# Tail of the attention pipeline: batch 59 done early, the last five batches one step ahead, tensor-engine transposes removed, and output tiles moved to other PSUM banks

A Trainium2 kernel in Tile, reviewed for correctness before it was run.

## The reference

~~~python
import numpy as np
import jax
import jax.numpy as jnp
def _softmax(x, axis=-1):
    return jax.nn.softmax(x, axis=axis)
def _gelu(x):
    return jax.nn.gelu(x, approximate=True)
def _silu(x):
    return jax.nn.silu(x)
def _sigmoid(x):
    return jax.nn.sigmoid(x)
def _layernorm(x, axis=-1, eps=1e-05):
    m = jnp.mean(x, axis=axis, keepdims=True)
    v = jnp.var(x, axis=axis, keepdims=True)
    return (x - m) / jnp.sqrt(v + eps)
def _scatter_add(tgt, idx, src, axis=0):
    return tgt.at[idx].add(src)
def _segment_sum(src, seg, n):
    return jax.ops.segment_sum(src, seg, n)
kernel_name = 'mk_cond_resid_d1_seqx_r2_bb4d94'
def setup_inputs(seed: int=0):
    np.random.seed(seed)
    _w = jnp.asarray
    def _rec_inputs():
        import jax
        import jax.numpy as jnp
        _rk = jax.random.key(seed)
        x = -0.0002928 + 1 * jax.random.normal(jax.random.fold_in(_rk, 1), (64, 128, 512), jnp.float32)
        _lenS = 128 - jax.random.randint(jax.random.fold_in(_rk, 7), (64,), 0, max(1, 128 // 4) + 1, jnp.int32)
        _lenS2 = 128 - jax.random.randint(jax.random.fold_in(_rk, 8), (64,), 0, max(1, 128 // 4) + 1, jnp.int32)
        fside_16xSxS_0 = -5.72187e-05 + 0.999849 * jax.random.normal(jax.random.fold_in(_rk, 11), (16, 128, 128), jnp.float32)
        cond_64 = -0.0265395 + 0.99382 * jax.random.normal(jax.random.fold_in(_rk, 13), (64, 64), jnp.float32)
        _validS = jnp.arange(128)[None, :] < _lenS[:, None]
        _validS2 = jnp.arange(128)[None, :] < _lenS2[:, None]
        _causal = jnp.tril(jnp.ones((128, 128), dtype=bool))
        mask_BxS_bk0 = jnp.logical_not(jnp.broadcast_to(_validS[:, :], (64, 128)))
        return (x, fside_16xSxS_0, cond_64, mask_BxS_bk0)
    x, fside_16xSxS_0, cond_64, mask_BxS_bk0 = _rec_inputs()
    def _L0_cond_setup():
        import jax, jax.numpy as jnp
        import numpy as np
        B, N, DIM, H, DH = (2, 1024, 512, 16, 64)
        INNER = H * DH
        EPS = 1e-05
        def layernorm(x, g):
            mean = jnp.mean(x, axis=-1, keepdims=True)
            var = jnp.var(x, axis=-1, keepdims=True)
            return (x - mean) * jax.lax.rsqrt(var + EPS) * g
        key = jax.random.key(seed)
        ks = jax.random.split(key, 10)
        x = jax.random.normal(ks[0], (B, N, DIM), dtype=jnp.float32)
        attn_bias = jax.random.normal(ks[1], (H, N, N), dtype=jnp.float32)
        mask = jax.random.randint(ks[2], (B, N), 0, 2).astype(bool)
        g_in = jnp.ones((DIM,), dtype=jnp.float32)
        null_attn_bias = jax.random.normal(ks[3], (H,), dtype=jnp.float32)
        null_kv = jax.random.normal(ks[4], (2, DH), dtype=jnp.float32)
        Wq = jax.random.normal(ks[5], (DIM, INNER), dtype=jnp.float32) * 0.02
        Wkv = jax.random.normal(ks[6], (DIM, 2 * DH), dtype=jnp.float32) * 0.02
        Wo = jax.random.normal(ks[7], (INNER, DIM), dtype=jnp.float32) * 0.02
        g_out = jnp.ones((DIM,), dtype=jnp.float32)
        return {'x': x, 'attn_bias': attn_bias, 'mask': mask, 'g_in': g_in, 'null_attn_bias': null_attn_bias, 'null_kv': null_kv, 'Wq': Wq, 'Wkv': Wkv, 'Wo': Wo, 'g_out': g_out}
    _L0_cond_all = _L0_cond_setup()
    _L0_cond_in = {k: v for k, v in _L0_cond_all.items() if k in ('g_in', 'null_attn_bias', 'Wq', 'Wkv', 'Wo', 'g_out')}
    del _L0_cond_all
    return {'x': x, 'fside_16xSxS_0': fside_16xSxS_0, 'cond_64': cond_64, 'mask_BxS_bk0': mask_BxS_bk0, 'L0_cond_g_in': _L0_cond_in['g_in'], 'L0_cond_null_attn_bias': _L0_cond_in['null_attn_bias'], 'L0_cond_Wq': _L0_cond_in['Wq'], 'L0_cond_Wkv': _L0_cond_in['Wkv'], 'L0_cond_Wo': _L0_cond_in['Wo'], 'L0_cond_g_out': _L0_cond_in['g_out']}
def reference(x, fside_16xSxS_0, cond_64, mask_BxS_bk0, L0_cond_g_in, L0_cond_null_attn_bias, L0_cond_Wq, L0_cond_Wkv, L0_cond_Wo, L0_cond_g_out):
    import jax
    import jax.numpy as jnp
    def _L0_cond_ref(x, attn_bias, mask, g_in, null_attn_bias, null_kv, Wq, Wkv, Wo, g_out):
        import jax, jax.numpy as jnp
        import numpy as np
        B, N, DIM, H, DH = (2, 1024, 512, 16, 64)
        INNER = H * DH
        EPS = 1e-05
        def layernorm(x, g):
            mean = jnp.mean(x, axis=-1, keepdims=True)
            var = jnp.var(x, axis=-1, keepdims=True)
            return (x - mean) * jax.lax.rsqrt(var + EPS) * g
        b, n, _ = x.shape
        scale = DH ** (-0.5)
        xn = layernorm(x, g_in)
        q = (xn @ Wq).reshape(b, n, H, DH).transpose(0, 2, 1, 3) * scale
        kv = xn @ Wkv
        k, v = (kv[..., :DH], kv[..., DH:])
        nk = jnp.broadcast_to(null_kv[0], (b, 1, DH))
        nv = jnp.broadcast_to(null_kv[1], (b, 1, DH))
        k = jnp.concatenate([nk, k], axis=1)
        v = jnp.concatenate([nv, v], axis=1)
        sim = jnp.einsum('bhid,bjd->bhij', q, k)
        null_col = jnp.broadcast_to(null_attn_bias[:, None, None], (H, n, 1))
        bias = jnp.concatenate([null_col, attn_bias], axis=-1)
        sim = sim + bias
        neg = -jnp.finfo(sim.dtype).max
        j = n + 1
        causal_mask = jnp.triu(jnp.ones((n, j), dtype=bool), k=j - n + 1)
        sim = jnp.where(causal_mask, neg, sim)
        mask_p = jnp.pad(mask, ((0, 0), (1, 0)), constant_values=True)
        sim = jnp.where(mask_p[:, None, None, :], sim, neg)
        attn = jax.nn.softmax(sim, axis=-1)
        out = jnp.einsum('bhij,bjd->bhid', attn, v)
        out = out.transpose(0, 2, 1, 3).reshape(b, n, INNER)
        out = out @ Wo
        return layernorm(out, g_out)
    x = x + _L0_cond_ref(x, fside_16xSxS_0, mask_BxS_bk0, L0_cond_g_in, L0_cond_null_attn_bias, cond_64, L0_cond_Wq, L0_cond_Wkv, L0_cond_Wo, L0_cond_g_out)
    return x
_drawn_inputs = setup_inputs
def setup_inputs(seed=0):
    import zlib
    import numpy as np
    out = dict(_drawn_inputs(seed))
    spreads = {'L0_cond_g_in': (1.0, 0.2), 'L0_cond_g_out': (1.0, 0.2)}
    factors = {}
    for name, (base, spread) in spreads.items():
        noise = np.random.default_rng([zlib.crc32(name.encode()), seed]).standard_normal(out[name].shape)
        drawn = base * np.exp(spread * noise) if base else spread * noise
        out[name] = jnp.asarray(drawn.astype(out[name].dtype))
    for name, factor in factors.items():
        out[name] = (out[name] * factor).astype(out[name].dtype)
    return out
~~~

## The kernel before

This version passed the check below.

~~~python
from contextlib import ExitStack
import concourse.bass as bass
import concourse.tile as tile
from concourse import mybir
from concourse.masks import make_identity
from concourse._compat import with_exitstack
FP = mybir.dt.float32
U8 = mybir.dt.uint8
AF = mybir.ActivationFunctionType
ALU = mybir.AluOpType
AX = mybir.AxisListType
PSUM = bass.MemoryType.PSUM
@with_exitstack
def kernel_body(
    ctx: ExitStack,
    tc: tile.TileContext,
    x: bass.AP,
    attn_bias: bass.AP,
    cond: bass.AP,
    mask: bass.AP,
    g_in: bass.AP,
    null_bias: bass.AP,
    w_q: bass.AP,
    w_kv: bass.AP,
    w_o: bass.AP,
    g_out: bass.AP,
    out: bass.AP,
):
    nc = tc.nc
    B, N, DIM = x.shape
    H = attn_bias.shape[0]
    DH = w_kv.shape[1] // 2
    P = 128
    KC = DIM // P
    NC = H // 2
    HC = NC // 2
    GB = 4
    NG = B // GB
    TOK = GB * N
    KVN = 2 * DH + H
    Q = 32
    NQ = P // Q
    NF = NC // 2
    R8 = 2 * NF
    NL = DH
    ROW = 1 + NL + N + 1
    LK, UK = slice(1, 1 + NL), slice(1 + NL, 1 + NL + N)
    assert NQ == GB and NQ == KC
    EPS = 1e-5
    NEG = -1.0e38
    XB = 3
    assert N == P and DH == 64 and TOK == 512
    ctx.enter_context(tc.manual_schedule())
    const = ctx.enter_context(tc.tile_pool(name="const", bufs=1))
    ps_s = ctx.enter_context(tc.tile_pool(name="ps_s", bufs=1, space=PSUM))
    ps_q = ctx.enter_context(tc.tile_pool(name="ps_q", bufs=1, space=PSUM))
    ps_y = ctx.enter_context(tc.tile_pool(name="ps_y", bufs=1, space=PSUM))
    ps_w = ctx.enter_context(tc.tile_pool(name="ps_w", bufs=2, space=PSUM))
    xp = ctx.enter_context(tc.tile_pool(name="xp", bufs=XB))
    rp = ctx.enter_context(tc.tile_pool(name="rp", bufs=2))
    xs, res, m8s = {}, {}, {}
    def load_x(m):
        g, t = divmod(m, GB)
        xs[m] = xp.tile([P, DIM], FP, tag="x", name=f"x_{m}")
        if g < 2:
            nc.sync.dma_start(out=xs[m], in_=x[m])
        else:
            nc.sync.dma_start(
                out=xs[m], in_=x[g * GB : (g + 1) * GB, t * Q : (t + 1) * Q, :]
            )
    def load_res(b):
        res[b] = rp.tile([P, DIM], FP, tag="res", name=f"res_{b}")
        nc.sync.dma_start(out=res[b], in_=x[b])
    gp = ctx.enter_context(tc.tile_pool(name="gp", bufs=2))
    def loads_late(n):
        if 1 <= n and not plain(n - 1):
            load_res(n - 1)
        if 0 <= n and plain(n):
            load_res(n)
        for m in (n + 13, n + 14):
            if m < B and (m > 2 * GB + 2) == (m == n + 14):
                load_x(m)
    def load_mask(g):
        m8s[g] = gp.tile([P, TOK], U8, tag="m8", name=f"m8_{g}")
        nc.sync.dma_start(
            out=m8s[g],
            in_=mask[g * GB : (g + 1) * GB].rearrange("b n -> (b n)").partition_broadcast(P),
        )
    wq = const.tile([P, KC, H * DH], FP, name="wq")
    gin = const.tile([P, KC], FP, name="gin")
    gin8 = const.tile([P, KC], FP, name="gin8")
    wkv = const.tile([P, KC, KVN], FP, name="wkv")
    nkb = const.tile([P, DH], FP, name="nkb")
    nvb = const.tile([P, DH], FP, name="nvb")
    nv2 = const.tile([P, 1], FP, name="nv2")
    nbh = const.tile([P, H], FP, name="nbh")
    biasp = const.tile([P, R8, NL + N], FP, name="biasp")
    wo = const.tile([P, NC, DIM], FP, name="wo")
    gob = const.tile([P, DIM], FP, name="gob")
    wq_r = w_q.rearrange("(kc p) f -> p kc f", p=P)
    for m in range(XB):
        load_x(m)
    xs[XB] = rp.tile([P, DIM], FP, tag="res", name=f"x_{XB}")
    nc.sync.dma_start(out=xs[XB], in_=x[XB])
    nc.scalar.dma_start(out=gin, in_=g_in.rearrange("(kc p) -> p kc", p=P))
    for kc in (2, 0):
        nc.scalar.dma_start(out=wq[:, kc, :], in_=wq_r[:, kc, :])
    for kc in (3, 1):
        nc.sync.dma_start(out=wq[:, kc, :], in_=wq_r[:, kc, :])
    nc.sync.dma_start(out=nkb, in_=cond[0].partition_broadcast(P))
    nc.sync.dma_start(
        out=wkv[:, :, 0 : 2 * DH], in_=w_kv.rearrange("(kc p) f -> p kc f", p=P)
    )
    def load_second():
        nc.sync.dma_start(out=nbh, in_=null_bias.partition_broadcast(P))
        nc.sync.dma_start(out=nvb, in_=cond[1].partition_broadcast(P))
        load_mask(0)
        for m in (4, 5, 6):
            load_x(m)
        load_bias(1)
        for r in range(2):
            nc.sync.dma_start(
                out=nv2[r * DH : (r + 1) * DH, :], in_=cond[1].unsqueeze(1)
            )
    def load_bias(u):
        rows = slice(u * DH, (u + 1) * DH)
        bias_r = attn_bias.rearrange("(u f r) i j -> u r i f j", u=2, r=2)[u]
        for r in range(2):
            rf = slice(r * NF, (r + 1) * NF)
            nc.sync.dma_start(out=biasp[rows, rf, 0:NL], in_=bias_r[r, 0:DH, :, 0:NL])
            nc.sync.dma_start(out=biasp[rows, rf, NL:], in_=bias_r[r, DH:N])
    def causal(u):
        rows = slice(0, P if u else DH)
        for keys, base in ((slice(0, NL), -DH * u), (slice(NL, NL + N), DH - DH * u)):
            nc.gpsimd.affine_select(
                biasp[rows, :, keys],
                biasp[rows, :, keys],
                pattern=[[0, R8], [-1, keys.stop - keys.start]],
                compare_op=ALU.is_ge,
                fill=NEG,
                base=base,
                channel_multiplier=1,
            )
    def load_late():
        nc.sync.dma_start(out=wo, in_=w_o.rearrange("(c p) e -> p c e", p=P))
        nc.sync.dma_start(out=gob, in_=g_out.partition_broadcast(P))
    ident = const.tile([P, P], FP, name="ident")
    make_identity(nc, ident)
    nhalf = const.tile([P, 1], FP, name="nhalf")
    nc.gpsimd.memset(nhalf, -0.5)
    nc.gpsimd.memset(biasp[0:DH], 0.0)
    warm = const.tile([P, 1], FP, name="warm")
    nc.scalar.activation(warm, nhalf, AF.Exp)
    aTb = const.tile([P, 6, R8, Q], FP, name="aTb")
    vnb = const.tile([P, DH + H], FP, name="vnb")
    sp = ctx.enter_context(tc.tile_pool(name="sp", bufs=2))
    bp = ctx.enter_context(tc.tile_pool(name="bp", bufs=2))
    hp = ctx.enter_context(tc.tile_pool(name="hp", bufs=2))
    small = ctx.enter_context(tc.tile_pool(name="small", bufs=4))
    dp = ctx.enter_context(tc.tile_pool(name="dp", bufs=2, space=bass.MemoryType.DRAM))
    xT, qT, kT, vs, nv, mneg = {}, {}, {}, {}, {}, {}
    stats = {}
    def norm_stats(m):
        st = small.tile([P, 6], FP, tag="st", name=f"st_{m}")
        nc.vector.bn_stats(st, xs[m])
        mv = small.tile([P, 2], FP, tag="mv", name=f"mv_{m}")
        nc.vector.bn_aggr(mv, st)
        rstd = small.tile([P, 1], FP, tag="rstd", name=f"rstd_{m}")
        nc.vector.tensor_scalar(rstd, mv[:, 1:2], EPS, None, ALU.add)
        nc.gpsimd.tensor_tensor(rstd, rstd, nhalf, ALU.pow)
        stats[m] = mv, rstd
    def norm_apply(m):
        mv, rstd = stats.pop(m)
        xm = xs[m]
        if m < GB:
            nc.vector.tensor_scalar(
                xm, xm, mv[:, 0:1], rstd, ALU.subtract, ALU.mult
            )
        else:
            nmr = small.tile([P, 1], FP, tag="nmr", name=f"nmr_{m}")
            nc.vector.tensor_scalar(nmr, mv[:, 0:1], rstd, -1.0, ALU.mult, ALU.mult)
            nc.scalar.activation(xm, xm, AF.Identity, bias=nmr, scale=rstd)
    def norm_T(m):
        g, t = divmod(m, GB)
        if t == 0:
            xT[g] = gp.tile([P, GB, KC, N], FP, tag="xT", name=f"xT_{g}")
        xh = xs.pop(m)
        pt = ps_w.tile([P, KC, P], FP, tag="w", name=f"pxT_{m}")
        for kc in range(KC):
            nc.tensor.transpose(pt[:, kc, :], xh[:, kc * P : (kc + 1) * P], ident)
        nc.scalar.copy(xT[g][:, t], pt)
    xbs = {}
    def tokens_T(m):
        g, t = divmod(m, GB)
        if t == 0:
            xbs[g] = hp.tile([P, NQ, KC, NQ, Q], FP, tag="xb", name=f"xb_{g}", bufs=1)
        nc.vector.transpose(
            xbs[g][:, :, :, t, :].rearrange("p j c q -> p c j q"),
            xs.pop(m).rearrange("p (c j k) -> p c j k", c=KC, k=Q),
        )
    xds = {}
    def tokens_out(g):
        xds[g] = dp.tile([P, NQ, KC * NQ * Q], FP, tag="xd", name=f"xd_{g}")
        nc.sync.dma_start(
            out=xds[g], in_=xbs.pop(g).rearrange("p j c t q -> p j (c t q)")
        )
    def tokens_in(g):
        xT[g] = gp.tile([P, GB, KC, N], FP, tag="xT", name=f"xT_{g}")
        xd = xds.pop(g).rearrange("(i p) j e -> j p i e", p=Q)
        for j in range(NQ):
            nc.sync.dma_start(
                out=xT[g][j * Q : (j + 1) * Q].rearrange("p i c n -> p i (c n)"),
                in_=xd[j],
            )
    ktok = {}
    def kv_mm(m, pkv=None):
        g, t = divmod(m, GB)
        if pkv is None:
            pkv = ps_w.tile([P, KVN], FP, tag="w", name=f"pkv_{m}")
        for kc in range(KC):
            nc.tensor.matmul(
                pkv,
                xT[g][:, t, kc, :],
                wkv[:, kc, :],
                start=(kc == 0),
                stop=(kc == KC - 1),
            )
        return pkv
    def kv_out(m, pkv):
        g, t = divmod(m, GB)
        k = bp.tile([P, 2, DH], FP, tag="ktok", name=f"ktok_{m}")
        nc.vector.tensor_copy(k, pkv[:, 0:DH].unsqueeze(1).broadcast_to([P, 2, DH]))
        ktok[m] = k
        if t == 0:
            vs[g] = hp.tile([P, GB, DH + H], FP, tag="vs", name=f"vs_{g}", bufs=3)
        nc.vector.tensor_tensor(vs[g][:, t, :], pkv[:, DH:], vnb, ALU.add)
    def nulls_move(g, ts):
        if ts.start == 0:
            nv[g] = hp.tile([P, GB, DH + H], FP, tag="nv", name=f"nv_{g}")
        lo, hi = slice(0, DH), slice(DH, P)
        n1, n0 = slice(DH, DH + R8), slice(DH + R8, DH + H)
        nc.scalar.copy(nv[g][lo, ts, n1], vs[g][lo, ts, n0])
        nc.scalar.copy(nv[g][hi, ts, n0], vs[g][hi, ts, n1])
        nc.sync.dma_start(
            out=nv[g][hi, ts, 0 : DH + R8], in_=vs[g][lo, ts, 0 : DH + R8]
        )
        nc.sync.dma_start(out=nv[g][lo, ts, n0], in_=vs[g][hi, ts, n0])
    def k_T(m, pk=None):
        if pk is None:
            pk = ps_w.tile([P, N], FP, tag="w", name=f"pkT_{m}")
        nc.tensor.transpose(pk, ktok.pop(m).rearrange("p r d -> p (r d)"), ident)
        return pk
    def kT_out(m, pk):
        kT[m] = hp.tile([P, N], FP, tag="kT", name=f"kT_{m}", bufs=6)
        nc.vector.tensor_copy(kT[m], pk)
    HK, HT, HF = KC // 2, TOK // 2, H * DH // 2
    lo_k, hi_k = slice(0, HK), slice(HK, KC)
    lo_t, hi_t = slice(0, HT), slice(HT, TOK)
    wS = const.tile([P, 3, HK, HF], FP, name="wS")
    a11, a12 = wq[:, lo_k, 0:HF], wq[:, hi_k, 0:HF]
    a21, a22 = wq[:, lo_k, HF:], wq[:, hi_k, HF:]
    s1, s2, s4 = (wS[:, i] for i in range(3))
    s3 = a21
    xS, prod, kept = {}, {}, {}
    def q_tile(g):
        qT[g] = gp.tile([P, NF, GB, 2, 2, DH], FP, tag="qT", name=f"qT_{g}")
    def q_part(g, c, lo=0, hi=GB):
        return qT[g][:, c % NF, lo:hi, :, c // NF, :]
    def q_plain(g, c):
        if c == 0:
            q_tile(g)
        pq = ps_q.tile([P, TOK], FP, tag="ac"[c % 2], name=f"pq_{g}_{c}")
        for kc in (2, 0, 3, 1):
            nc.tensor.matmul(
                pq,
                wq[:, kc, c * P : (c + 1) * P],
                xT[g][:, :, kc, :],
                start=(kc == 2),
                stop=(kc == 1),
            )
        nc.scalar.copy(
            q_part(g, c), pq.rearrange("p (t h i) -> p t h i", t=GB, h=2)
        )
    def weight_sums():
        nc.vector.tensor_tensor(s1, a21, a22, ALU.add)
        nc.vector.tensor_tensor(s2, s1, a11, ALU.subtract)
        nc.vector.tensor_tensor(s4, a12, s2, ALU.subtract)
    def weight_sum_3():
        nc.gpsimd.tensor_tensor(s3, a11, a21, ALU.subtract)
    def token_sum(g, k):
        xS[g, k] = gp.tile([P, GB // 2, HK, N], FP, tag=f"xS{k}", name=f"xS{k}_{g}", bufs=1)
        lo, hi = xT[g][:, 0 : GB // 2], xT[g][:, GB // 2 :]
        b11, b12 = lo[:, :, lo_k], hi[:, :, lo_k]
        b21, b22 = lo[:, :, hi_k], hi[:, :, hi_k]
        p, m = {
            1: (b12, b11),
            2: (b22, xS.get((g, 1))),
            3: (b22, b12),
            4: (b21, xS.get((g, 2))),
        }[k]
        nc.gpsimd.tensor_tensor(xS[g, k], p, m, ALU.subtract)
    def product(g, f, k, pool, tag, start=True):
        if start:
            prod[tag] = pool.tile([P, HT], FP, tag=tag, name=f"p{tag}_{g}_{f}_{k}")
        lo, hi = xT[g][:, 0 : GB // 2], xT[g][:, GB // 2 :]
        t1, t2, t3, t4 = (xS.get((g, i)) for i in range(1, 5))
        w, t = {
            1: (a11, lo[:, :, lo_k]),
            2: (a12, lo[:, :, hi_k]),
            3: (s4, hi[:, :, hi_k]),
            4: (a22, t4),
            5: (s1, t1),
            6: (s2, t2),
            7: (s3, t3),
        }[k]
        for kc in range(HK):
            nc.tensor.matmul(
                prod[tag],
                w[:, kc, f * P : (f + 1) * P],
                t[:, :, kc, :],
                start=(start and kc == 0),
                stop=(kc == HK - 1),
                skip_group_check=not start,
            )
    def keep(tag, name):
        kept[name] = bp.tile([P, HT], FP, tag=f"k{name}", name=f"k{name}", bufs=1)
        nc.scalar.copy(kept[name], prod[tag])
    def q_out(g, c, toks, tag, name=None):
        lo = toks.start // N
        o = q_part(g, c, lo, lo + 2)
        p = prod[tag].rearrange("p (t h i) -> p t h i", t=2, h=2)
        if name is None:
            nc.scalar.copy(o, p)
        else:
            k = kept.pop(name).rearrange("p (t h i) -> p t h i", t=2, h=2)
            nc.vector.tensor_tensor(o, p, k, ALU.add)
    S, nmax, rsum = {}, {}, {}
    def mask_neg(g):
        mneg[g] = gp.tile([P, GB, NL + N], FP, tag="mneg", name=f"mneg_{g}", bufs=1)
        m8 = m8s.pop(g).rearrange("p (t j) -> p t j", t=GB)
        for keys, m in ((slice(0, NL), m8[:, :, 0:NL]), (slice(NL, NL + N), m8)):
            nc.vector.tensor_scalar(
                mneg[g][:, :, keys], m, 0.0, NEG, ALU.is_equal, ALU.mult
            )
    def bias_add(b):
        g, t = divmod(b, GB)
        S[b] = sp.tile([P, R8, ROW], FP, tag="s", name=f"s_{b}")
        nc.gpsimd.tensor_tensor(
            S[b][:, :, 1 : ROW - 1],
            biasp,
            mneg[g][:, t].unsqueeze(1).broadcast_to([P, R8, NL + N]),
            ALU.add,
        )
    def null_copy(b):
        g, t = divmod(b, GB)
        nc.gpsimd.tensor_copy(
            S[b][:, :, 0 : ROW : ROW - 1],
            nv[g][:, t, DH:].rearrange("p (k e) -> p e k", k=2),
        )
    KEYS = LK, UK
    WITH_NULL = slice(0, 1 + NL), slice(1 + NL, ROW)
    def scores(b, hf):
        g, t = divmod(b, GB)
        nk = N if hf == 1 else NL
        ps = ps_s.tile([P, 2, NF, N], FP, tag="s", name=f"ps_{b}_{hf}")
        pv = ps.rearrange("p r f j -> p r (f j)")[:, :, 0 : NF * nk].rearrange(
            "p r (f j) -> p r f j", f=NF
        )
        for f in range(NF):
            if hf == 1:
                for r in range(2):
                    rows = slice(r * DH, (r + 1) * DH)
                    nc.tensor.matmul(
                        pv[:, r, f, :],
                        qT[g][rows, f, t, 1].rearrange("p u i -> p (u i)"),
                        kT[b][rows, :],
                        start=True,
                        stop=True,
                    )
            else:
                for r in range(2):
                    rows = slice(r * DH, (r + 1) * DH)
                    for u in range(2):
                        nc.tensor.matmul(
                            pv[u * DH : (u + 1) * DH, r, f, :],
                            qT[g][rows, f, t, 0, u],
                            kT[b][rows, 0:NL],
                            start=True,
                            stop=True,
                        )
        pss[b, hf] = pv
    pss = {}
    def scores_add(b, hf):
        sv = S[b][:, :, KEYS[hf]].rearrange("p (r f) j -> p r f j", r=2)
        nc.vector.tensor_tensor(sv, pss.pop((b, hf)), sv, ALU.add)
    def scores_max(b, hf):
        if hf == 0:
            nmax[b] = small.tile([P, 2, R8], FP, tag="nmax", name=f"nmax_{b}")
        nc.vector.tensor_reduce(
            nmax[b][:, hf], S[b][:, :, WITH_NULL[hf]], AX.X, ALU.max, negate=True
        )
    def exps(b, hf, lo=0, hi=R8):
        if hf == 0 and lo == 0:
            rsum[b] = small.tile([P, 2, R8], FP, tag="rsum", name=f"rsum_{b}")
        for k in range(lo, hi):
            row = S[b][:, k, WITH_NULL[hf]]
            nc.scalar.activation(
                row,
                row,
                AF.Exp,
                bias=nmax[b][:, hf, k : k + 1],
                accum_out=rsum[b][:, hf, k : k + 1],
            )
    def exps_half(b, hf):
        exps(b, hf)
        rinv(b, hf)
        scale(b, hf)
    rinvs = {}
    def rinv(b, hf):
        rinvs[b, hf] = small.tile([P, R8], FP, tag="rinv", name=f"rinv_{b}_{hf}")
        nc.vector.reciprocal(rinvs[b, hf], rsum[b][:, hf])
    def scale(b, hf):
        sv = S[b][:, :, KEYS[hf]]
        nc.gpsimd.tensor_tensor(
            sv,
            sv,
            rinvs.pop((b, hf)).unsqueeze(2).broadcast_to([P, R8, sv.shape[2]]),
            ALU.mult,
        )
    oT, ys = {}, {}
    sbs = {}
    B2 = B - 8
    aTbs = [aTb]
    def second_aTb():
        aTb2 = hp.tile([P, 6, R8, Q], FP, tag="xb", name="aTb2", bufs=1)
        nc.gpsimd.memset(aTb2, 0.0)
        aTbs.append(aTb2)
    def aT_of(b):
        return aTbs[b % 2 if b >= B2 else 0]
    def blocks_T(b):
        sb = hp.tile([P, 6, R8, Q], FP, tag="sb", name=f"sb_{b}", bufs=1)
        nc.vector.transpose(
            sb.rearrange("p j e q -> p e j q"),
            S[b][:, :, 1 : ROW - 1].rearrange("p e (j k) -> p e j k", k=Q),
        )
        sbs[b] = sb
    def blocks_move(b):
        sb = sbs.pop(b)
        for u in range(2):
            for i in range(2):
                src = slice((2 * u + i) * Q, (2 * u + i + 1) * Q)
                for j in range(3 + i):
                    dst = slice(j * Q, (j + 1) * Q)
                    jL = j - 2 * u
                    jU, iU = 2 + j, 2 + 2 * u + i
                    if 0 <= jL <= i:
                        js, is_ = slice(jL, jU + 1, jU - jL), slice(i, iU + 1, iU - i)
                    else:
                        js, is_ = slice(jU, jU + 1), slice(iU, iU + 1)
                    nc.sync.dma_start(
                        out=aT_of(b)[dst, is_].rearrange("p s e q -> p s (e q)"),
                        in_=sb[src, js].rearrange("p s e q -> p s (e q)"),
                    )
    def attn_T_pe(b):
        for r in range(2):
            rf = slice(r * NF, (r + 1) * NF)
            pt = ps_q.tile([P, NF, N], FP, tag="ac"[r], name=f"paT_{b}_{r}")
            for f in range(NF):
                nc.tensor.transpose(pt[:, f, :], S[b][:, r * NF + f, UK], ident)
            to = aT_of(b)[:, 2:, rf, :].rearrange("p s f q -> p f s q")
            pt = pt.rearrange("p f (s q) -> p f s q", q=Q)
            if r == 0:
                nc.vector.tensor_copy(to, pt)
            else:
                nc.scalar.copy(to, pt)
        pt = ps_q.tile([P, R8, DH], FP, tag="a", name=f"paL_{b}")
        for k in range(R8):
            for u in range(2):
                rows = slice(u * DH, (u + 1) * DH)
                nc.tensor.matmul(
                    pt[rows, k, :],
                    S[b][rows, k, LK],
                    ident[rows, rows],
                    start=True,
                    stop=True,
                )
        nc.vector.tensor_copy(
            aT_of(b)[:, 0:2].rearrange("p s e q -> p e s q"),
            pt.rearrange("p e (s q) -> p e s q", q=Q),
        )
    def values(b):
        g, t = divmod(b, GB)
        oT[b] = bp.tile([P, NC, N], FP, tag="oT", name=f"oT_{b}")
        po = [
            ps_w.tile([P, 2, 2, NF, Q], FP, tag="w", name=f"po_{b}_{u}")
            for u in range(2)
        ]
        lo, hi = slice(0, DH), slice(DH, P)
        parts = [
            (0, 0, lo, vs[g][lo, t, 0:DH], slice(0, 2)),
            (1, 0, hi, nv[g][hi, t, 0:DH], slice(0, 2)),
            (0, 1, slice(0, P), vs[g][:, t, 0:DH], slice(2, 4)),
            (1, 1, slice(0, P), vs[g][:, t, 0:DH], slice(4, 6)),
        ]
        for u, half, rows, vals, slots in parts:
            for r in range(2):
                nc.tensor.matmul(
                    po[u][r * DH : (r + 1) * DH, half],
                    vals,
                    aT_of(b)[rows, slots, r * NF : (r + 1) * NF],
                    start=True,
                    stop=True,
                )
        for u in range(2):
            nc.scalar.activation(
                oT[b][:, u * NF : (u + 1) * NF, :].rearrange(
                    "p f (s q) -> p s f q", q=Q
                ),
                po[u].rearrange("p h i f q -> p (h i) f q"),
                AF.Identity,
                bias=nv2,
            )
    def out_mm(b):
        py = ps_w.tile([P, DIM], FP, tag="w", name=f"py_{b}")
        for c in range(NC):
            nc.tensor.matmul(
                py, oT[b][:, c, :], wo[:, c, :], start=(c == 0), stop=(c == NC - 1)
            )
        ys[b] = py
    HE = DIM // 2
    P_LAST = B - 7
    lo_e, hi_e = slice(0, HE), slice(HE, DIM)
    lo_c, hi_c = slice(0, HC), slice(HC, NC)
    wT = const.tile([P, 4, HC, HE], FP, name="wT")
    e11, e12 = wo[:, lo_c, lo_e], wo[:, lo_c, hi_e]
    e21, e22 = wo[:, hi_c, lo_e], wo[:, hi_c, hi_e]
    yS = {}
    def paired(p):
        return 1 <= p <= P_LAST and p % 2 == 1
    def plain(b):
        return not (paired(b) or paired(b - 1))
    def out_weight_sum(k):
        p, m = ((e12, e11), (e22, wT[:, 0]), (e22, e12), (e21, wT[:, 1]))[k]
        nc.gpsimd.tensor_tensor(wT[:, k], p, m, ALU.subtract)
    def out_sums(p):
        yS[p] = bp.tile([P, HC, N], FP, tag="yS", name=f"yS_{p}", bufs=1)
        h11, h12 = oT[p][:, lo_c], oT[p][:, hi_c]
        h21, h22 = oT[p + 1][:, lo_c], oT[p + 1][:, hi_c]
        nc.gpsimd.tensor_tensor(yS[p], h21, h22, ALU.add)
        nc.gpsimd.tensor_tensor(h21, h11, h21, ALU.subtract)
        nc.gpsimd.tensor_tensor(h11, yS[p], h11, ALU.subtract)
        nc.gpsimd.tensor_tensor(h12, h12, h11, ALU.subtract)
    def out_product(p, k, pool, tag, start=True):
        key = "y" + tag
        if start:
            prod[key] = pool.tile([P, HE], FP, tag=tag, name=f"py{tag}_{p}_{k}")
        a, b = oT[p], oT[p + 1] if p + 1 in oT else None
        h, w = {
            1: lambda: (a[:, lo_c], e11),
            2: lambda: (a[:, hi_c], e21),
            3: lambda: (a[:, hi_c], e22),
            4: lambda: (b[:, hi_c], wT[:, 3]),
            5: lambda: (yS[p], wT[:, 0]),
            6: lambda: (a[:, lo_c], wT[:, 1]),
            7: lambda: (b[:, lo_c], wT[:, 2]),
        }[k]()
        for c in range(HC):
            nc.tensor.matmul(
                prod[key],
                h[:, c, :],
                w[:, c, :],
                start=(start and c == 0),
                stop=(c == HC - 1),
                skip_group_check=not start,
            )
    def out_keep(tag, name, slot):
        kept[name] = bp.tile([P, HE], FP, tag=f"k{slot}", name=f"k{name}", bufs=1)
        if name == "yu2":
            nc.vector.tensor_copy(kept[name], prod["y" + tag])
        else:
            nc.scalar.copy(kept[name], prod["y" + tag])
    def out_part(b, e, tag, name=None):
        if b not in ys:
            ys[b] = hp.tile([P, DIM], FP, tag="y", name=f"y_{b}", bufs=3)
        o = ys[b][:, lo_e if e == 0 else hi_e]
        if name is None:
            nc.scalar.copy(o, prod["y" + tag])
        else:
            nc.vector.tensor_tensor(o, prod["y" + tag], kept.pop(name), ALU.add)
    yn = {}
    def pair_stats(b):
        st = small.tile([P, 6], FP, tag="st", name=f"sto_{b}")
        nc.vector.bn_stats(st, ys[b])
        mv = small.tile([P, 2], FP, tag="mvo", name=f"mvo_{b}")
        nc.vector.bn_aggr(mv, st)
        rstd = small.tile([P, 1], FP, tag="rstdo", name=f"rstdo_{b}")
        nc.vector.tensor_scalar(rstd, mv[:, 1:2], EPS, None, ALU.add)
        yn[b] = mv, rstd
    def pair_pow(b):
        nc.gpsimd.tensor_tensor(yn[b][1], yn[b][1], nhalf, ALU.pow)
    def pair_norm(b):
        mv, rstd = yn.pop(b)
        nmr = small.tile([P, 1], FP, tag="nmro", name=f"nmro_{b}")
        nc.vector.tensor_scalar(nmr, mv[:, 0:1], rstd, -1.0, ALU.mult, ALU.mult)
        yn[b] = ps_y.tile([P, DIM], FP, tag="Y", name=f"yn_{b}")
        nc.scalar.activation(yn[b], ys[b], AF.Identity, bias=nmr, scale=rstd)
    def pair_residual(b):
        z = yn.pop(b)
        nc.vector.tensor_tensor(z, z, gob, ALU.mult)
        nc.vector.tensor_tensor(ys[b], z, res.pop(b), ALU.add)
    def out_stats(b):
        st = small.tile([P, 6], FP, tag="st", name=f"sto_{b}")
        nc.vector.bn_stats(st, ys[b])
        mv = small.tile([P, 2], FP, tag="mvo", name=f"mvo_{b}")
        nc.vector.bn_aggr(mv, st)
        rstd = small.tile([P, 1], FP, tag="rstdo", name=f"rstdo_{b}")
        nc.vector.tensor_scalar(rstd, mv[:, 1:2], EPS, None, ALU.add)
        nc.gpsimd.tensor_tensor(rstd, rstd, nhalf, ALU.pow)
        y = hp.tile([P, DIM], FP, tag="y", name=f"y_{b}", bufs=3)
        nc.vector.scalar_tensor_tensor(
            y, ys.pop(b), mv[:, 0:1], gob, ALU.subtract, ALU.mult
        )
        if b == B - 1:
            nc.vector.scalar_tensor_tensor(y, y, rstd, res.pop(b), ALU.mult, ALU.add)
        else:
            yr[b] = y, rstd
        ys[b] = y
    yr = {}
    def residual(b):
        y, rstd = yr.pop(b)
        nc.scalar.activation(y, y, AF.Copy, scale=rstd)
        nc.gpsimd.tensor_tensor(y, y, res.pop(b), ALU.add)
    def store(b):
        nc.sync.dma_start(out=out[b], in_=ys.pop(b))
    def weights_q(kc):
        if kc < 2:
            nc.vector.tensor_scalar(
                wq[:, kc, :], wq[:, kc, :], gin8[:, kc : kc + 1], None, ALU.mult
            )
        else:
            nc.scalar.activation(
                wq[:, kc, :], wq[:, kc, :], AF.Copy, scale=gin8[:, kc : kc + 1]
            )
    prods = {}
    def null_order(out, heads):
        for u in range(2):
            nc.vector.tensor_copy(
                out[:, (1 - u) * R8 : (2 - u) * R8].rearrange("p (r f) -> p r f", r=2),
                heads[:, u * R8 : (u + 1) * R8].rearrange("p (f r) -> p r f", r=2),
            )
    def weights_kv_prod(kc):
        prods[kc] = sp.tile([P, H, DH], FP, tag="s", name=f"prod_{kc}")
        nc.gpsimd.tensor_tensor(
            prods[kc],
            wq[:, kc, :].rearrange("p (h d) -> p h d", d=DH),
            nkb.unsqueeze(1).broadcast_to([P, H, DH]),
            ALU.mult,
        )
    def weights_kv(kc):
        nc.vector.tensor_scalar(
            wkv[:, kc, 0 : 2 * DH], wkv[:, kc, 0 : 2 * DH], gin[:, kc : kc + 1], None, ALU.mult
        )
        nq = small.tile([P, H], FP, tag="nq", name=f"nq_{kc}")
        nc.vector.tensor_reduce(nq, prods.pop(kc), AX.X, ALU.add)
        null_order(wkv[:, kc, 2 * DH :], nq)
    def step(n):
        def ok(b, end=B):
            return 0 <= b < end
        qg, part = divmod(n + 6, GB)
        mkv, mk, mb = n + 6, n + 5, n + 11
        mns = [m for m in (n + 10, n + 12) if ok(m) and (m >= 2 * GB) == (m == n + 12)]
        q, f = ok(qg, NG), part
        last_g, last_f = divmod(n + 5, GB)
        fast, last = q and qg > 0, 0 < last_g < NG
        p12, p4, p5673 = n - 1, n - 3, n - 2
        first, third, second = paired(p12), paired(p4), paired(p5673)
        one = ok(n - 1) and plain(n - 1)
        fill = n <= 0
        soft = ok(n + 1) and not fill
        if part == 0 and ok(qg + 1, NG) and n + 6 >= 0:
            load_mask(qg + 1)
        if second:
            out_sums(p5673)
        elif ok(n + 2) and n >= 0:
            bias_add(n + 2)
            null_copy(n + 2)
        if third:
            pair_pow(p4)
        for m in mns:
            norm_stats(m)
        if fast and f == 0 and fill:
            for k in range(1, 5):
                token_sum(qg, k)
            if n == -2:
                weight_sum_3()
        if n == -4:
            bias_add(0)
            bias_add(1)
        if ok(n + 2) and n < 0:
            null_copy(n + 2)
        if third:
            out_product(p4, 4, ps_y, "X", start=False)
        if one:
            out_mm(n - 1)
            out_stats(n - 1)
        if fast:
            if f == 0:
                q_tile(qg)
            if n % 2:
                product(qg, f, 2, ps_w, "w")
        if last:
            product(last_g, last_f, 4, ps_q, "a", start=False)
        if soft:
            exps(n + 1, 0, 0, 4)
        if third:
            out_part(p4 + 1, 0, "X")
        if last:
            q_out(last_g, HC + last_f, lo_t, "a")
            product(last_g, last_f, 3, ps_q, "c", start=False)
            q_out(last_g, last_f, hi_t, "c", "u2")
        if third:
            pair_stats(p4 + 1)
        if 2 * GB <= mb < B:
            tokens_T(mb)
            if (mb + 1) % GB == 0:
                tokens_out(mb // GB)
        if (n + 7) % GB == 0 and 2 <= (n + 7) // GB < NG:
            tokens_in((n + 7) // GB)
        if soft:
            exps(n + 1, 0, 4)
            rinv(n + 1, 0)
            scale(n + 1, 0)
        if third:
            pair_pow(p4 + 1)
        if fast and f == 0 and not fill:
            for k in range(1, 3):
                token_sum(qg, k)
        if second and ok(n + 2):
            bias_add(n + 2)
            null_copy(n + 2)
        if ok(n + 1) and fill:
            exps_half(n + 1, 0)
        if part == 3 and ok(n + 3):
            nulls_move((n + 3) // GB, slice(0, GB - 1))
        if part == 0 and ok(n + 2):
            nulls_move((n + 2) // GB, slice(GB - 1, GB))
        if first:
            out_product(p12, 1, ps_y, "X")
        if fast and n % 2 == 0:
            product(qg, f, 2, ps_w, "w")
        elif q and not fast:
            q_plain(qg, 2 * f)
        if soft:
            exps(n + 1, 1, 0, 2)
        if third:
            pair_norm(p4)
            pair_residual(p4)
        if second:
            out_product(p5673, 5, ps_y, "Y")
            out_keep("Y", "yp5", "u3")
        if first:
            out_keep("X", "yp1", "p1")
            out_product(p12, 2, ps_w, "w")
            out_part(p12, 0, "w", "yp1")
        if soft:
            exps(n + 1, 1, 2, 4)
        if soft and not second:
            exps(n + 1, 1, 4, 6)
        if fast:
            product(qg, f, 1, ps_q, "a")
            keep("a", "p1")
            q_out(qg, f, lo_t, "w", "p1")
        if soft and not second:
            exps(n + 1, 1, 6)
            rinv(n + 1, 1)
            scale(n + 1, 1)
        if third:
            pair_norm(p4 + 1)
        if second:
            out_product(p5673, 6, ps_y, "X", start=False)
            out_keep("X", "yu2", "yu2")
        if soft and second:
            exps(n + 1, 1, 4)
            rinv(n + 1, 1)
            scale(n + 1, 1)
        for m in mns:
            norm_apply(m)
        if fast and f == 0 and not fill:
            for k in range(3, 5):
                token_sum(qg, k)
        if fast:
            product(qg, f, 5, ps_q, "c")
        if second:
            out_product(p5673, 7, ps_y, "X", start=False)
            out_part(p5673 + 1, 1, "X", "yp5")
            out_product(p5673, 3, ps_y, "Y", start=False)
            if part == 3 and q:
                mask_neg(qg)
            out_part(p5673, 1, "Y", "yu2")
        if ok(n + 1) and fill:
            exps(n + 1, 1)
        if one:
            residual(n - 1)
        if ok(n + 2):
            scores(n + 2, 0)
            scores_add(n + 2, 0)
            if ok(n + 1) and fill:
                rinv(n + 1, 1)
                scale(n + 1, 1)
        if third:
            pair_residual(p4 + 1)
        if soft and n + 1 < B - 2:
            blocks_T(n + 1)
        if ok(n + 2):
            scores_max(n + 2, 0)
        if n == B - 2:
            attn_T_pe(n)
        if ok(n):
            values(n)
        elif fast:
            product(qg, f, 6, ps_q, "a", start=False)
            keep("a", "u2")
        if n + 1 in sbs:
            blocks_move(n + 1)
        if ok(n + 2):
            scores(n + 2, 1)
            scores_add(n + 2, 1)
            scores_max(n + 2, 1)
        if fast and ok(n):
            product(qg, f, 6, ps_q, "a", start=False)
            keep("a", "u2")
        elif q and not fast:
            q_plain(qg, 2 * f + 1)
        if n + 10 < 2 * GB:
            norm_T(n + 10)
        if ok(mkv) and mkv >= GB - 1:
            pk = ps_w.tile([P, KVN + N], FP, tag="w", name=f"pk_{mkv}")
            k_T(mk, pk[:, KVN:])
            kv_mm(mkv, pk[:, 0:KVN])
        if one:
            store(n - 1)
        if third:
            store(p4)
            store(p4 + 1)
        loads_late(n)
        if fast:
            product(qg, f, 7, ps_q, "a", start=False)
            keep("a", "u3")
            q_out(qg, HC + f, hi_t, "c", "u3")
        if second:
            pair_stats(p5673)
        if ok(mkv) and mkv >= GB - 1:
            kT_out(mk, pk[:, KVN:])
            kv_out(mkv, pk[:, 0:KVN])
        if ok(mk) and not ok(mkv):
            kT_out(mk, k_T(mk))
        if ok(n + 1) and fill:
            blocks_T(n + 1)
            blocks_move(n + 1)
        if 0 <= n < 4:
            out_weight_sum(n)
        if n == B2 - 2:
            second_aTb()
        if n == -4:
            for m in range(GB - 1):
                kv_out(m, kv_mm(m))
                if m:
                    kT_out(m - 1, k_T(m - 1))
        if part == 3 and 0 < qg < NG and not second:
            mask_neg(qg)
    def keep_busy(k):
        pb = ps_s.tile([P, P], FP, tag="s", name="busy")
        for _ in range(k):
            nc.tensor.matmul(pb, ident, ident, start=True, stop=True)
    nc.vector.tensor_scalar(gin8, gin, DH**-0.5, None, ALU.mult)
    norm_stats(0)
    norm_stats(1)
    norm_apply(0)
    norm_T(0)
    norm_stats(2)
    norm_apply(1)
    norm_T(1)
    norm_stats(3)
    norm_apply(2)
    norm_T(2)
    keep_busy(8)
    norm_apply(3)
    norm_T(3)
    keep_busy(10)
    load_second()
    weights_q(2)
    weights_q(0)
    weights_q(3)
    weights_q(1)
    nc.gpsimd.memset(aTb, 0.0)
    for kc in range(2):
        weights_kv_prod(kc)
    nc.vector.tensor_scalar(vnb[:, 0:DH], nvb, -1.0, None, ALU.mult)
    null_order(vnb[:, DH:], nbh)
    causal(1)
    load_bias(0)
    for n in range(-6, B - 1):
        step(n)
        if n == -6:
            for kc in range(2):
                weights_kv(kc)
            for kc in range(2, KC):
                weights_kv_prod(kc)
            load_late()
        if n == -5:
            for kc in range(2, KC):
                weights_kv(kc)
            causal(0)
            mask_neg(0)
            weight_sums()
    load_res(B - 1)
    attn_T_pe(B - 1)
    values(B - 1)
    out_mm(B - 2)
    out_stats(B - 2)
    residual(B - 2)
    store(B - 2)
    out_mm(B - 1)
    out_stats(B - 1)
    store(B - 1)
_INS = [
    "x",
    "fside_16xSxS_0",
    "cond_64",
    "mask_BxS_bk0",
    "L0_cond_g_in",
    "L0_cond_null_attn_bias",
    "L0_cond_Wq",
    "L0_cond_Wkv",
    "L0_cond_Wo",
    "L0_cond_g_out",
]
_OUTS = [((64, 128, 512), "float32")]
def kernel(**inputs):
    import numpy as _np
    import concourse.bacc as _bacc
    import concourse.tile as _tile
    from concourse import mybir as _mybir
    from concourse.bass_utils import run_bass_kernel_spmd as _run
    nc = _bacc.Bacc("TRN2", target_bir_lowering=False, num_devices=1)
    arrays, args = {}, []
    for name in _INS:
        a = _np.ascontiguousarray(inputs[name])
        arrays[f"in_{name}_dram"] = a
        args.append(nc.dram_tensor(f"in_{name}_dram", a.shape, _mybir.dt.from_np(a.dtype), kind="ExternalInput").ap())
    for i, (shape, dtype) in enumerate(_OUTS):
        dt = _mybir.dt.from_np(_np.dtype(dtype))
        args.append(nc.dram_tensor(f"out_{i}_dram", shape, dt, kind="ExternalOutput").ap())
    with _tile.TileContext(nc) as tc:
        kernel_body(tc, *args)
    r = _run(nc, [arrays], core_ids=[0])
    got = tuple(r.results[0][f"out_{i}_dram"] for i in range(len(_OUTS)))
    return got[0]
~~~

## The change

The last batches had little left to overlap with, and the final two went through a separate tensor-engine transpose path. The change slips batch 59 in early at steps 56 to 58, keeping its scores in a freed `xT` slot. Batches 60 to 63 then run one step sooner, so every batch uses the block-transpose and DMA path, with a second staging tile in a freed `qT` slot. The tail's output projections go to idle PSUM banks (`c`, `X`, `Y`), and their statistics move later in the step so that they do not delay the softmax.

~~~diff
--- before.py
+++ after.py
@@ -341,11 +341,15 @@
         for keys, m in ((slice(0, NL), m8[:, :, 0:NL]), (slice(NL, NL + N), m8)):
             nc.vector.tensor_scalar(
                 mneg[g][:, :, keys], m, 0.0, NEG, ALU.is_equal, ALU.mult
             )
+    B3 = B - 6
     def bias_add(b):
         g, t = divmod(b, GB)
-        S[b] = sp.tile([P, R8, ROW], FP, tag="s", name=f"s_{b}")
+        if b == B3 + 1:
+            S[b] = gp.tile([P, R8, ROW], FP, tag="xT", name=f"s_{b}")
+        else:
+            S[b] = sp.tile([P, R8, ROW], FP, tag="s", name=f"s_{b}")
         nc.gpsimd.tensor_tensor(
             S[b][:, :, 1 : ROW - 1],
             biasp,
             mneg[g][:, t].unsqueeze(1).broadcast_to([P, R8, NL + N]),
@@ -428,8 +432,9 @@
             ALU.mult,
         )
     oT, ys = {}, {}
     sbs = {}
+    sb2 = []
     B2 = B - 8
     aTbs = [aTb]
     def second_aTb():
         aTb2 = hp.tile([P, 6, R8, Q], FP, tag="xb", name="aTb2", bufs=1)
@@ -437,9 +442,14 @@
         aTbs.append(aTb2)
     def aT_of(b):
         return aTbs[b % 2 if b >= B2 else 0]
     def blocks_T(b):
-        sb = hp.tile([P, 6, R8, Q], FP, tag="sb", name=f"sb_{b}", bufs=1)
+        if b > B3 and b % 2:
+            if not sb2:
+                sb2.append(gp.tile([P, 6, R8, Q], FP, tag="qT", name="sb2"))
+            sb = sb2[0]
+        else:
+            sb = hp.tile([P, 6, R8, Q], FP, tag="sb", name=f"sb_{b}", bufs=1)
         nc.vector.transpose(
             sb.rearrange("p j e q -> p e j q"),
             S[b][:, :, 1 : ROW - 1].rearrange("p e (j k) -> p e j k", k=Q),
         )
@@ -460,35 +470,8 @@
                     nc.sync.dma_start(
                         out=aT_of(b)[dst, is_].rearrange("p s e q -> p s (e q)"),
                         in_=sb[src, js].rearrange("p s e q -> p s (e q)"),
                     )
-    def attn_T_pe(b):
-        for r in range(2):
-            rf = slice(r * NF, (r + 1) * NF)
-            pt = ps_q.tile([P, NF, N], FP, tag="ac"[r], name=f"paT_{b}_{r}")
-            for f in range(NF):
-                nc.tensor.transpose(pt[:, f, :], S[b][:, r * NF + f, UK], ident)
-            to = aT_of(b)[:, 2:, rf, :].rearrange("p s f q -> p f s q")
-            pt = pt.rearrange("p f (s q) -> p f s q", q=Q)
-            if r == 0:
-                nc.vector.tensor_copy(to, pt)
-            else:
-                nc.scalar.copy(to, pt)
-        pt = ps_q.tile([P, R8, DH], FP, tag="a", name=f"paL_{b}")
-        for k in range(R8):
-            for u in range(2):
-                rows = slice(u * DH, (u + 1) * DH)
-                nc.tensor.matmul(
-                    pt[rows, k, :],
-                    S[b][rows, k, LK],
-                    ident[rows, rows],
-                    start=True,
-                    stop=True,
-                )
-        nc.vector.tensor_copy(
-            aT_of(b)[:, 0:2].rearrange("p s e q -> p e s q"),
-            pt.rearrange("p e (s q) -> p e s q", q=Q),
-        )
     def values(b):
         g, t = divmod(b, GB)
         oT[b] = bp.tile([P, NC, N], FP, tag="oT", name=f"oT_{b}")
         po = [
@@ -520,9 +503,12 @@
                 AF.Identity,
                 bias=nv2,
             )
     def out_mm(b):
-        py = ps_w.tile([P, DIM], FP, tag="w", name=f"py_{b}")
+        pool, tag = ps_w, "w"
+        if b > P_LAST:
+            pool, tag = (ps_q, "c") if b == P_LAST + 2 else (ps_y, "XY"[b % 2])
+        py = pool.tile([P, DIM], FP, tag=tag, name=f"py_{b}")
         for c in range(NC):
             nc.tensor.matmul(
                 py, oT[b][:, c, :], wo[:, c, :], start=(c == 0), stop=(c == NC - 1)
             )
@@ -675,16 +661,18 @@
         p12, p4, p5673 = n - 1, n - 3, n - 2
         first, third, second = paired(p12), paired(p4), paired(p5673)
         one = ok(n - 1) and plain(n - 1)
         fill = n <= 0
-        soft = ok(n + 1) and not fill
+        eb = n + 1 if n < B3 else n + 2
+        nb = n + 2 if n < B3 - 1 else n + 3
+        soft = ok(eb) and not fill
         if part == 0 and ok(qg + 1, NG) and n + 6 >= 0:
             load_mask(qg + 1)
         if second:
             out_sums(p5673)
-        elif ok(n + 2) and n >= 0:
-            bias_add(n + 2)
-            null_copy(n + 2)
+        elif ok(nb) and n >= 0:
+            bias_add(nb)
+            null_copy(nb)
         if third:
             pair_pow(p4)
         for m in mns:
             norm_stats(m)
@@ -695,24 +683,25 @@
                 weight_sum_3()
         if n == -4:
             bias_add(0)
             bias_add(1)
-        if ok(n + 2) and n < 0:
-            null_copy(n + 2)
+        if ok(nb) and n < 0:
+            null_copy(nb)
         if third:
             out_product(p4, 4, ps_y, "X", start=False)
         if one:
             out_mm(n - 1)
-            out_stats(n - 1)
+            if n == 1:
+                out_stats(0)
         if fast:
             if f == 0:
                 q_tile(qg)
             if n % 2:
                 product(qg, f, 2, ps_w, "w")
         if last:
             product(last_g, last_f, 4, ps_q, "a", start=False)
         if soft:
-            exps(n + 1, 0, 0, 4)
+            exps(eb, 0, 0, 4)
         if third:
             out_part(p4 + 1, 0, "X")
         if last:
             q_out(last_g, HC + last_f, lo_t, "a")
@@ -726,23 +715,25 @@
                 tokens_out(mb // GB)
         if (n + 7) % GB == 0 and 2 <= (n + 7) // GB < NG:
             tokens_in((n + 7) // GB)
         if soft:
-            exps(n + 1, 0, 4)
-            rinv(n + 1, 0)
-            scale(n + 1, 0)
+            exps(eb, 0, 4)
+            rinv(eb, 0)
+            scale(eb, 0)
         if third:
             pair_pow(p4 + 1)
         if fast and f == 0 and not fill:
             for k in range(1, 3):
                 token_sum(qg, k)
-        if second and ok(n + 2):
-            bias_add(n + 2)
-            null_copy(n + 2)
+        if part == 3 and ok(n + 3):
+            nulls_move((n + 3) // GB, slice(0, GB - 1))
+        if n == B3 - 1:
+            mask_neg(qg)
+        if second and ok(nb):
+            bias_add(nb)
+            null_copy(nb)
         if ok(n + 1) and fill:
             exps_half(n + 1, 0)
-        if part == 3 and ok(n + 3):
-            nulls_move((n + 3) // GB, slice(0, GB - 1))
         if part == 0 and ok(n + 2):
             nulls_move((n + 2) // GB, slice(GB - 1, GB))
         if first:
             out_product(p12, 1, ps_y, "X")
@@ -750,9 +741,9 @@
             product(qg, f, 2, ps_w, "w")
         elif q and not fast:
             q_plain(qg, 2 * f)
         if soft:
-            exps(n + 1, 1, 0, 2)
+            exps(eb, 1, 0, 2)
         if third:
             pair_norm(p4)
             pair_residual(p4)
         if second:
@@ -762,28 +753,28 @@
             out_keep("X", "yp1", "p1")
             out_product(p12, 2, ps_w, "w")
             out_part(p12, 0, "w", "yp1")
         if soft:
-            exps(n + 1, 1, 2, 4)
+            exps(eb, 1, 2, 4)
         if soft and not second:
-            exps(n + 1, 1, 4, 6)
+            exps(eb, 1, 4, 6)
         if fast:
             product(qg, f, 1, ps_q, "a")
             keep("a", "p1")
             q_out(qg, f, lo_t, "w", "p1")
         if soft and not second:
-            exps(n + 1, 1, 6)
-            rinv(n + 1, 1)
-            scale(n + 1, 1)
+            exps(eb, 1, 6)
+            rinv(eb, 1)
+            scale(eb, 1)
         if third:
             pair_norm(p4 + 1)
         if second:
             out_product(p5673, 6, ps_y, "X", start=False)
             out_keep("X", "yu2", "yu2")
         if soft and second:
-            exps(n + 1, 1, 4)
-            rinv(n + 1, 1)
-            scale(n + 1, 1)
+            exps(eb, 1, 4)
+            rinv(eb, 1)
+            scale(eb, 1)
         for m in mns:
             norm_apply(m)
         if fast and f == 0 and not fill:
             for k in range(3, 5):
@@ -793,40 +784,51 @@
         if second:
             out_product(p5673, 7, ps_y, "X", start=False)
             out_part(p5673 + 1, 1, "X", "yp5")
             out_product(p5673, 3, ps_y, "Y", start=False)
-            if part == 3 and q:
+            if part == 3 and q and n < B3 - 1:
                 mask_neg(qg)
             out_part(p5673, 1, "Y", "yu2")
         if ok(n + 1) and fill:
             exps(n + 1, 1)
-        if one:
-            residual(n - 1)
-        if ok(n + 2):
-            scores(n + 2, 0)
-            scores_add(n + 2, 0)
+        if one and n == 1:
+            residual(0)
+        if n == B3 - 1:
+            exps_half(B3 + 1, 0)
+            exps(B3 + 1, 1, 0, 3)
+        if n == B3:
+            blocks_T(B3 + 1)
+            blocks_move(B3 + 1)
+        if ok(nb):
+            scores(nb, 0)
+            scores_add(nb, 0)
             if ok(n + 1) and fill:
                 rinv(n + 1, 1)
                 scale(n + 1, 1)
         if third:
             pair_residual(p4 + 1)
-        if soft and n + 1 < B - 2:
-            blocks_T(n + 1)
-        if ok(n + 2):
-            scores_max(n + 2, 0)
-        if n == B - 2:
-            attn_T_pe(n)
+        if soft:
+            blocks_T(eb)
+        if ok(nb):
+            scores_max(nb, 0)
+        if one and n > 1:
+            out_stats(n - 1)
+            residual(n - 1)
         if ok(n):
             values(n)
         elif fast:
             product(qg, f, 6, ps_q, "a", start=False)
             keep("a", "u2")
-        if n + 1 in sbs:
-            blocks_move(n + 1)
-        if ok(n + 2):
-            scores(n + 2, 1)
-            scores_add(n + 2, 1)
-            scores_max(n + 2, 1)
+        if eb in sbs:
+            blocks_move(eb)
+        if n == B3 - 1:
+            exps(B3 + 1, 1, 3)
+            rinv(B3 + 1, 1)
+            scale(B3 + 1, 1)
+        if ok(nb):
+            scores(nb, 1)
+            scores_add(nb, 1)
+            scores_max(nb, 1)
         if fast and ok(n):
             product(qg, f, 6, ps_q, "a", start=False)
             keep("a", "u2")
         elif q and not fast:
@@ -856,8 +858,15 @@
             kT_out(mk, k_T(mk))
         if ok(n + 1) and fill:
             blocks_T(n + 1)
             blocks_move(n + 1)
+        if n == B3 - 2:
+            bias_add(B3 + 1)
+            null_copy(B3 + 1)
+            for hf in range(2):
+                scores(B3 + 1, hf)
+                scores_add(B3 + 1, hf)
+                scores_max(B3 + 1, hf)
         if 0 <= n < 4:
             out_weight_sum(n)
         if n == B2 - 2:
             second_aTb()
@@ -913,9 +922,8 @@
             causal(0)
             mask_neg(0)
             weight_sums()
     load_res(B - 1)
-    attn_T_pe(B - 1)
     values(B - 1)
     out_mm(B - 2)
     out_stats(B - 2)
     residual(B - 2)
~~~

## The check

The check is the build for the chip, then a run in the instruction-level simulator with its race detector on. The run must end, and the outputs must be finite and agree with the reference within bounds. The ways it can end:

A. it passes
B. a data race: two accesses to the same memory (SBUF, PSUM or DRAM) that nothing orders, a PSUM bank conflict among them
C. a semaphore race: a wait that different increments can meet, or an increment or clear that is not ordered with a wait and can change what the wait sees
D. deadlock or hang: instructions wait on each other for ever, whether the build finds the cycle, the simulator stops, or the run times out
E. NaN or inf turns up in an output or on the way
F. wrong values: finite, but they differ from the reference by more than the check allows
G. a read of memory that was never written or still holds another tile's data, or an access out of bounds
H. the build refuses the kernel: no space, an operand or instruction that the hardware rules do not allow, or a check of the builder such as low-precision accumulation
I. the chip stops the program with an error

## The review, before the run

Constants: B=64, GB=4, B2=56, B3=58, P_LAST=57. The plain batches are 0 and 59..63.

**Index coverage.** `nb` runs …58 (n=56), 60 (57), 61, 62, 63 (n=60). Batch 59 is scored at the end of n=56. `eb` gives 58 (n=57), then 60..63 (n=58..61). Batch 59's exps run at n=57 and its `blocks_T` at n=58. Every batch is handled exactly once.

**Borrowed slots.**
- `S[59]` needs 8·194=1552 floats in an `xT` slot of 2048. `xT[14]` is last read by `product(last_g, last_f, 3, …)` at n=54, and the write comes at n=56. Safe.
- `sb2` needs 1536 floats in a `qT` slot of 4096. `qT[14]` is last read by `scores(59,1)` at n=56, and the first write is at n=58. Safe.
- `S[60]` to `S[63]` each reuse a slot whose `blocks_T` ran in the previous step. Safe.
- `mneg` has one buffer. `bias_add(59)` (n=56) precedes `mask_neg(15)` (n=57), which precedes `bias_add(60)`. Safe.
- `nv[15]`: `nulls_move` now precedes `null_copy(60)` at n=57. `vs[15]` holds t=0..2 by n=56, and t=3 is moved at n=58. Safe.
- `aTbs`: the moves of 60, 61, 62 and 63 each follow `values` of b−2. The move of 59 follows `values(57)`. Safe.

**PSUM.** The pools still total 8 banks. `py` is 512 fp32, the one-bank limit on the Trainium skill's PSUM page. `c` is idle after n=58, so `out_mm(59)` at n=60 is fine. `X` ends with `out_part(58,0)` at n=60 and `Y` with `pair_residual(58)` at n=60, before `py_60` (n=61) and `py_61` (n=62). `py_62` and `py_63` follow `out_stats(60)` and `out_stats(61)`.

**Sync queue.** `load_res(59)` at n=59 waits for `pair_residual(57)` at n=60. Nothing ahead of that op needs a later sync DMA. No cycle.

**Queries for batch 60: the least trusted place.** `scores(60, 0)` now runs at n=57 and reads `qT[15]` at t=0 for every f and u, that is c = 4u+f = 0..7. The query products take two steps:
- `fast` uses `divmod(n + 6, GB)`. For group 15, f=0..3 fall at n=54..57. It writes c=f for `lo_t` (`q_out(qg, f, lo_t, "w", "p1")`) and c=4+f for `hi_t`.
- `last` uses `divmod(n + 5, GB)`, one step later. It writes c=4+f for `lo_t` (`q_out(last_g, HC + last_f, lo_t, "a")`) and c=f for `hi_t`.

At n=57, `last_g, last_f` is (15, 2), so c=6 is the newest upper chunk with `lo_t`. Chunk c=7 for t=0 and t=1 is written only when n+5=63, at the start of n=58. `q_plain` serves only group 0, so nothing else writes it.

The old code scored batch 60 at n=58, after that write; for group g the score step 4g−2 equals the final `last` step. Moving `nb` ahead by one breaks that zero-slack order. The change moved `mask_neg` and `nulls_move` earlier for batch 60, but not this last query product.

The matmul at f=3, u=1 therefore reads `qT[g][rows, 3, 0, 0, 1]` before any write into that part of `qT[15]`. Tile orders reads only after writes that come earlier in the code, so the n=58 write becomes a write after a read and no wait protects the reader. `qT[15]` took `qT[13]`'s slot at n=54, so those bytes still belong to `qT[13]`, and the simulator refuses such a read. Without that refusal, heads 14 and 15 of batch 60 would be scored with batch 52's queries, giving finite wrong values. The old writes are ordered through the slot release, so this is not a race.

Batch 61 (n=58) needs the same c=7 `lo_t`, and batches 62 and 63 need c=3 `hi_t`. All are written at the start of n=58, so they are safe. `scores(59)` uses `qT[14]`, complete at n=54. `kT[60]` exists from n=55.

**Numerics.** The arithmetic is unchanged apart from the transpose path.

Chances: A 3%, B 3%, C 1%, D 3%, E 3%, F 7%, G 78%, H 2%, I 0%.
Forecast: G.

## The result

The version read memory that it had not written, or went out of bounds.

~~~text
RuntimeError: Attempt to read data for sbuf tensor qT_15_10594 (id: 1600) accessed memory that's potentially conflicting with
  - qT_13_9153 (line 266, id: 1395)
~~~

## The repair

A later version passed the same check. Against the failing version:

~~~diff
--- before.py
+++ after.py
@@ -664,7 +664,8 @@
         fill = n <= 0
         eb = n + 1 if n < B3 else n + 2
         nb = n + 2 if n < B3 - 1 else n + 3
-        soft = ok(eb) and not fill
+        soft = ok(eb) and not fill and n != B3
+        sc = ok(nb) and n != B3 - 1
         if part == 0 and ok(qg + 1, NG) and n + 6 >= 0:
             load_mask(qg + 1)
         if second:
@@ -749,7 +750,18 @@
         if second:
             out_product(p5673, 5, ps_y, "Y")
             out_keep("Y", "yp5", "u3")
-        if first:
+        if n == B3:
+            out_keep("X", "yp1", "p1")
+            scores(eb, 0)
+            scores_add(eb, 0)
+            scores_max(eb, 0)
+            out_product(p12, 2, ps_w, "w")
+            out_part(p12, 0, "w", "yp1")
+            scores(eb, 1)
+            scores_add(eb, 1)
+            exps_half(eb, 0)
+            scores_max(eb, 1)
+        elif first:
             out_keep("X", "yp1", "p1")
             out_product(p12, 2, ps_w, "w")
             out_part(p12, 0, "w", "yp1")
@@ -798,7 +810,7 @@
         if n == B3:
             blocks_T(B3 + 1)
             blocks_move(B3 + 1)
-        if ok(nb):
+        if sc:
             scores(nb, 0)
             scores_add(nb, 0)
             if ok(n + 1) and fill:
@@ -808,7 +820,7 @@
             pair_residual(p4 + 1)
         if soft:
             blocks_T(eb)
-        if ok(nb):
+        if sc:
             scores_max(nb, 0)
         if one and n > 1:
             out_stats(n - 1)
@@ -824,10 +836,17 @@
             exps(B3 + 1, 1, 3)
             rinv(B3 + 1, 1)
             scale(B3 + 1, 1)
-        if ok(nb):
+        if n == B3:
+            exps(eb, 1)
+            rinv(eb, 1)
+            scale(eb, 1)
+        if sc:
             scores(nb, 1)
             scores_add(nb, 1)
             scores_max(nb, 1)
+        if n == B3:
+            blocks_T(eb)
+            blocks_move(eb)
         if fast and ok(n):
             product(qg, f, 6, ps_q, "a", start=False)
             keep("a", "u2")
~~~

## Which parts matter

Each of these was run through the same check:

- only the part of the repair at lines 667 to 667 (from `soft = ok(eb) and not fill`) of the failing version: read memory that it had not written, or went out of bounds, as before
- only the part of the repair at lines 752 to 752 (from `if first:`) of the failing version: read memory that it had not written, or went out of bounds, as before
- only the part of the repair at lines 831 to 831 (from `if fast and ok(n):`) of the failing version: read memory that it had not written, or went out of bounds, as before
- the repair without its part at lines 801 to 801 (from `if ok(nb):`) of the failing version: read memory that it had not written, or went out of bounds, as before
- the repair without its part at lines 811 to 811 (from `if ok(nb):`) of the failing version: passed the check
- the repair without its part at lines 831 to 831 (from `if fast and ok(n):`) of the failing version: gave wrong values ("output 0 (64, 128, 512): relative error 3.653e-02 (under 2e-2 is asked for); farthest at (60, 109, 201): -3.6935982704162598 for 0.8822135925292969")

## Why

**The fault.** The line `nb = n + 2 if n < B3 - 1 else n + 3`, with `B3 = B - 6` = 58, makes step n=57 score batch 60. Before the change that happened at n=58. The call is `scores(nb, 0)` under `if ok(nb):`.

For hf=0 it reads `qT[g][rows, f, t, 0, u]` with g=15, t=0, f=0..3 and u=0..1. By `q_part`, these are chunks c = 4u+f = 0..7.

Chunk c = 4+f for tokens 0 and 1 is written by `q_out(last_g, HC + last_f, lo_t, "a")`, where `last_g, last_f = divmod(n + 5, GB)`. At n=57, n+5 is 62, which gives (15, 2), so c=6 is the newest. c=7 needs n+5=63, that is n=58. The lower chunks c=0..3 for those tokens are all written by n=57. Only f=3, u=1 is missing.

The `qT` tag has two slots, so `qT[15]` took over the slot of `qT[13]`. The bytes that had not been rewritten still belonged to `qT[13]`. The message says this: `qT_15_10594` conflicts with `qT_13_9153`. The n=58 write comes later in the code, so nothing makes the read wait for it.

**The repair.**
- `sc = ok(nb) and n != B3 - 1`, put in place of `ok(nb)`, takes batch 60's scoring out of n=57.
- The block under `if n == B3:` scores batch 60 at n=58. That is after the `if last:` write of c=7, which stands earlier in the same step.

The read now follows the write in code order, so this cures the fault and does not merely quiet the check.

The other parts follow from that move. At n=58 the `soft` path would start `exps(eb, 0, 0, 4)` before the scores, so `soft` gains `and n != B3`. The exps, `rinv`, `scale`, `blocks_T` and `blocks_move` of batch 60 are then placed by hand in that step.

**What the runs decide.**
- The parts at 667, 752 and 831, each alone, fail as before, because each leaves the early scoring at n=57.
- The repair without 801 fails as before. With everything else in place, the early `scores(nb, 0)` and `scores_add(nb, 0)` alone bring the fault back. This ties the fault to that call.
- The repair without 811 passes. The early `scores_max(nb, 0)` then reduces `S[60]` before its scores are added. The later `scores_max(eb, 0)` allocates a new `nmax[60]` and computes it again, so that guard is not needed for correctness.
- The repair without 831 gives wrong values, farthest at (60, 109, 201). With `soft` false at n=58, nothing else transposes or moves batch 60. By the code, `values(60)` then uses what `blocks_move(58)` left in `aTbs[0]`. This is a hazard of the repair, separate from the original fault.

The borrowed `xT` and `qT` slots, the new banks in `out_mm`, the later `out_stats` and the removal of `attn_T_pe` are untouched by the repair, and the repaired version passes. They have nothing to do with the fault.

**Not settled.** The message names tiles and no step; n=57 comes from counting. `scores(nb, 1)` at n=57 would read the same missing chunk in its other half, but no run leaves only that call early. Producing c=7 one step sooner instead of scoring later might also do: not run.

## On a chip

It would do harm: the matmul would take c=7 from the bytes left by `qT[13]`, so heads 14 and 15 of batch 60 would be scored with batch 52's queries, giving finite wrong attention with no error. This rests on the code alone (slot reuse, and nothing that makes a read wait for a write that comes later in the code); no run shows it.

## The review in hindsight

The review was right in both letter and cause. The deciding step was not to take the queries of batch 60 as ready but to count both of their producers against the new score step: `divmod(n + 6, GB)` for one part and `divmod(n + 5, GB)` for the other. It found that "Chunk c=7 for t=0 and t=1 is written only when n+5=63, at the start of n=58", while `scores(60, 0)` had moved to n=57.

It also named the tile whose bytes would be met, `qT[13]`, and the tool message shows that tile. It separated G from B by noting that the old writes are ordered through the slot release and that the n=58 write is a write after the read, and from F by the simulator's refusal of such a read.

Its findings on the borrowed slots, the PSUM banks and the sync queue agree with the repaired version, which keeps those lines and passes. The account has no real flaw.

## What to carry to other kernels

When a change moves a consumer one trip earlier in a hand-ordered pipeline, list every producer of each operand and count the trip in which its last piece is written. An operand filled over two steps by different index formulas may have had no slack at all. Here `mask_neg` and `nulls_move` were moved forward for the same batch, and one remaining producer was enough to fail. When one batch is taken off the common path, count each of its stages again: the repair without its `blocks_T` and `blocks_move` gave wrong values for that batch.
